# A change to a kernel

A Trainium2 kernel in raw Bass for eight cores. Each change is traced through the code before it is run; then its result is given, and at the end why.

## The inputs

The reference program's inputs, by name, type and shape, before any split over the cores:

~~~text
L0_attn_x: float32 [2, 2048, 256]
L0_attn_wq: float32 [256, 256]
L0_attn_bq: float32 [256]
L0_attn_wu: float32 [256, 256]
L0_attn_bu: float32 [256]
L0_ffn_ln_gamma: float32 [256]
L0_ffn_ln_beta: float32 [256]
L0_ffn_fc1_q: int32 [256, 1024]
L0_ffn_fc1_scales: float32 [2, 1024]
L0_ffn_fc1_bias: float32 [1024]
L0_ffn_fc2_q: int32 [1024, 256]
L0_ffn_fc2_scales: float32 [8, 256]
L0_ffn_fc2_bias: float32 [256]
~~~

## The kernel

This version passes the check below. Parts that the changes do not touch are left out, as marked.

~~~python
from contextlib import ExitStack
import numpy as np
import concourse.bass as bass
import concourse.mybir as mybir
F32 = mybir.dt.float32
F32R = mybir.dt.float32r
I32 = mybir.dt.int32
ALU = mybir.AluOpType
ACT = mybir.ActivationFunctionType
AX = mybir.AxisListType
NCORES = 8
P = 128
EMB = 256
HD = 16
CH = EMB // HD
ROWS = 512
GROUPS = ROWS // P
EH = EMB // P
PLACES = CH // EH
F = 1024
FC = F // P
# ... lines 22 to 27 left out
QT = 512
QS = P * CH // QT
VW = 32
# ... lines 31 to 38 stand in the diff
HALVES = 2 * CHUNKS
NEWTON = 3
FC1_UNITS = [("fc1", f, k) for f in range(FC) for k in range(EH)]
FC2_UNITS = [("fc2", h, f) for h in range(EH) for f in range(FC)]
UNITS = [("keys", 1), ("keys", 2), ("turn_h", 0), ("turn_h", 1), ("turn_q", 0), ("turn_q", 1), ("keys", 3)]\
    + FC1_UNITS[:3] + [("tops",)] + FC1_UNITS[3:] + [("turn_x", 0), ("turn_x", 1)] + FC2_UNITS
# ... lines 45 to 55 left out
    places, unit, projected = {}, 0, 0
    for i, (halves, before, chunks, behind) in enumerate(STEPS):
# ... lines 58 to 75 left out
WEIGHED_BEFORE = {n: chunks.start for halves, _, chunks, _ in STEPS for n in halves}
for n in range(RING, HALVES):
    assert (n - RING) // 2 < WEIGHED_BEFORE[n]
def build_program():
    nc = bass.Bass("TRN2", target_bir_lowering=False, num_devices=NCORES)
# ... lines 81 to 93 stand in the diff
        def sb(name, shape, dt=F32):
            return ctx.enter_context(nc.sbuf_tensor(name, shape, dt))
        def sem(name):
            return ctx.enter_context(nc.semaphore(name))
        with ExitStack() as early:
            w1_again = early.enter_context(nc.sbuf_tensor("w1_again", [P, EH * F], I32))
            w2_again = early.enter_context(nc.sbuf_tensor("w2_again", [P, FC * EMB], I32))
            w_lo = early.enter_context(nc.sbuf_tensor("w_lo", [P, FC * EMB], F32R))
            w1_int = early.enter_context(nc.sbuf_tensor("w1_int", [P, EH * F], I32))
            w2_int = early.enter_context(nc.sbuf_tensor("w2_int", [P, FC * EMB], I32))
            key_rows = early.enter_context(nc.sbuf_tensor("key_rows", [P, CH, 2 * COPIES, 2, HD], F32R))
            query_rows = early.enter_context(nc.sbuf_tensor("query_rows", [P, CH, 2, 2, HD], F32R))
            q0_hi = early.enter_context(nc.sbuf_tensor("q0_hi", [P, CH, HD], F32R))
            q0_lo = early.enter_context(nc.sbuf_tensor("q0_lo", [P, CH, HD], F32R))
        ring = sb("ring", [P, RING, 2 * QT])
        y_hi = sb("y_hi", [P, FC, ROWS], F32R)
        y_lo = sb("y_lo", [P, FC, ROWS], F32R)
        keys = sb("keys", [P, GROUPS, CH, P], F32R)
# ... lines 112 to 118 stand in the diff
        hT = sb("hT", [P, EH, ROWS])
        hT_hi = sb("hT_hi", [P, EH, ROWS], F32R)
        hT_lo = sb("hT_lo", [P, EH, ROWS], F32R)
        wq_sb = sb("wq_sb", [P, EH, EMB])
        wu_sb = sb("wu_sb", [P, EH, EMB])
# ... lines 124 to 129 stand in the diff
        own_diag = sb("own_diag", [P, LATER, P])
        q_sq = sb("q_sq", [P, GROUPS, EMB])
        y_tanh_sb = sb("y_tanh_sb", [P, 2, ROWS])
        y_sb = sb("y_sb", [P, 2, ROWS])
        y_pre = sb("y_pre", [P, 3, ROWS])
        u = sb("u", [P, EH, ROWS])
# ... lines 136 to 138 left out
        ones = sb("ones", [P, P])
# ... lines 140 to 142 left out
        ln_mv = sb("ln_mv", [P, GROUPS, 2])
        ln_half = sb("ln_half", [P, 2 * GROUPS])
        ln_rstd = sb("ln_rstd", [P, 2 * GROUPS])
# ... lines 146 to 156 left out
        res = sb("res", [P, 2, EH, P])
        acc_T = sb("acc_T", [P, QT])
        attn = sb("attn", [P, EH, P])
# ... lines 160 to 166 stand in the diff
        half_max = q_hi[:, 0, 0, :].bitcast(F32).rearrange("p (t h) -> p t h", h=2)
        row_max = q_hi[:, 0, 1, 0:CHUNKS].bitcast(F32)
# ... lines 169 to 171 left out
        gate = hn[:, :, :].rearrange("p g e -> p (g e)").rearrange("p (h n) -> p h n", h=EH)
# ... lines 173 to 178 left out
        bq_c, bu_c, gamma_c, beta_c, b2_c = (column(EH) for _ in range(5))
# ... lines 180 to 182 left out
        scores_ps = ctx.enter_context(nc.psum_tensor("scores", [P, SCORE_SLOTS * 2 * QT], F32))
        accs_ps = ctx.enter_context(nc.psum_tensor("accs", [P, 2 * QT], F32))
# ... lines 185 to 196 stand in the diff
        value_ones_ready = sem("value_ones_ready")
        x0_cols_loaded = sem("x0_cols_loaded")
# ... lines 199 to 204 stand in the diff
        first_centred = sem("first_centred")
        centred = sem("centred")
        ln_step = [sem("ln_first_step"), sem("ln_rest_step")]
        xn_ready = sem("xn_ready")
        hn_ready = sem("hn_ready")
        q_rows_ready = sem("q_rows_ready")
        q0_hi_ready = sem("q0_hi_ready")
        q0_lo_ready = sem("q0_lo_ready")
        key_hi_spread = [sem("key_hi_first_spread"), sem("key_hi_rest_spread")]
        key_lo_spread = [sem("key_lo_first_spread"), sem("key_lo_rest_spread")]
        query_hi_spread = sem("query_hi_spread")
# ... lines 216 to 222 stand in the diff
        stacked = [None] + [sem(f"stacked{g}") for g in range(1, GROUPS)]
        q_sq_ready = sem("q_sq_ready")
        values_ready = sem("values_ready")
# ... lines 226 to 271 left out
        def rows_of(g):
            return slice(g * P, (g + 1) * P)
# ... lines 274 to 281 left out
        def s_place(g, h):
            return acc_ps[g % 2][:, h * P:(h + 1) * P] if g < GROUPS - 1 else bank[h][:, 0:P]
# ... lines 284 to 290 stand in the diff
        def spread_queries(part, half):
            return query_rows[:, half * CH // 2:(half + 1) * CH // 2, part, :, :]
        def row_part(part, which):
            n = which.stop - which.start
# ... lines 295 to 304 stand in the diff
            sp.dma_start(wu_sb[:, :, :], wu_t).then_inc(late_loaded, 16)
            def stack(g, part, key_place, query_place):
                flat = part[:, g - 1, :, :].bitcast(F32)
                for copy in range(COPIES):
                    for place in key_place:
                        start = copy * K_ROWS + place * HD
                        sp.dma_start(keys[start:start + HD, g, :, :].bitcast(F32)
# ... lines 312 to 317 left out
            for g in range(1, GROUPS):
                sp.wait_ge(q_hi_ready, 1 if g < LATER else 2)
                stack(g, q_hi, (0, 2), (0, 1))
                sp.wait_ge(q_lo_ready, 1 if g < LATER else 2)
                stack(g, q_lo, (1, 3), (2, 3))
            def store(again):
                for g in range(GROUPS):
                    if g < GROUPS - 1:
                        sp.wait_ge(res_ready, again * (GROUPS - 1) + g + 1)
                    else:
                        sp.wait_ge(last_res_ready, EH * (again + 1))
# ... lines 329 to 335 left out
            sp.wait_ge(wide_ready, 1)
# ... lines 337 to 339 left out
            with sp.If(is_wide):
                sp.dma_start(w1_again[:, :], fc1_q).then_inc(w_loaded[0], 16)
                sp.dma_start(w2_again[:, :], fc2_q).then_inc(w_loaded[1], 16)
                sp.wait_ge(neg_ready, 2)
# ... lines 344 to 346 left out
                for b in range(2):
                    sp.wait_ge(stored[b], 2 * 16 * GROUPS // 2)
        @block.gpsimd
        def _(pool):
            pool.memset(ones[:, :], 1.0).then_inc(ones_ready, 1)
# ... lines 352 to 356 left out
            pool.memset(values[:, :, :, HD:VW], 1.0).then_inc(value_ones_ready, 1)
            pool.wait_ge(ones_ready, 1)
            pool.tensor_scalar(ones_r[:, :], ones[0:2, :], 1.0, 0.0, ALU.mult, ALU.add).then_inc(ones_r_ready, 1)
            def square(g):
                pool.wait_ge(values_ready, g + 1)
                pool.tensor_tensor(q_sq[:, g, :].rearrange("p (c d) -> p c d", d=HD), values[:, g, :, 0:HD],
                                   values[:, g, :, 0:HD], ALU.mult).then_inc(q_sq_ready, 1)
            def round_weights(n):
                pool.wait_ge(w_loaded[n], 16)
                pool.tensor_scalar((w1_hi, w2_hi)[n][:, :], (w1_int, w2_int)[n][:, :], -128.0, 1.0,
                                   ALU.add, ALU.mult).then_inc(w_hi_ready, 1)
            pool.wait_ge(q0_hi_ready, 1)
            for half in range(2):
                pool.tensor_scalar(spread_queries(0, half), q0_hi[:, half * CH // 2:(half + 1) * CH // 2, :].bitcast(F32).unsqueeze(2)
                                   .to_broadcast([P, CH // 2, 2, HD]), 1.0, 0.0, ALU.mult, ALU.add).then_inc(query_hi_spread, 1)
            pool.wait_ge(own_diag_ready, 1)
# ... lines 373 to 384 stand in the diff
                                 q_rows[:, g, :].rearrange("p (h d c) -> p h c d", h=EH, d=HD)).then_inc(values_ready, 1)
                square(g)
            for h in range(EH):
                pool.wait_ge(side_free, side_count(0, ("turn_h", h)))
                pool.tensor_scalar(hT_hi[:, h, :], hT[:, h, :], 1.0, 0.0, ALU.mult, ALU.add).then_inc(hT_hi_ready, 1)
# ... lines 390 to 396 stand in the diff
                    n = again * FC + f
                    pool.wait_ge(y_ready, n + 1)
                    pool.tensor_scalar(y_hi[:, f, :], y[f % 2], 1.0, 0.0, ALU.mult, ALU.add).then_inc(y_hi_ready, 1)
                    pool.wait_ge(y_hi_ready, n + 1)
                    pool.tensor_tensor(y_lo[:, f, :], y[f % 2], y_hi[:, f, :].bitcast(F32), ALU.subtract)\
# ... lines 402 to 410 left out
            def finish(again):
                for g in range(GROUPS - 1):
# ... lines 413 to 415 left out
                        pool.wait_ge(stored[g % 2], 16 * (again * 2 + g // 2))
# ... lines 417 to 423 stand in the diff
            pool.wait_ge(x_cols_loaded, 16)
# ... lines 425 to 428 left out
            with pool.If(is_wide):
                feed_forward(1)
                pool.wait_ge(gate_ready, 2 * GROUPS)
# ... lines 432 to 444 stand in the diff
            act.wait_ge(values_ready, 1)
            act.activation(q_sq[:, 0, :].rearrange("p (c d) -> p c d", d=HD), values[:, 0, :, 0:HD], ACT.Square)\
                .then_inc(q_sq_ready, 1)
            act.wait_ge(q0_lo_ready, 1)
            for half in range(2):
                act.activation(spread_queries(1, half), q0_lo[:, half * CH // 2:(half + 1) * CH // 2, :].bitcast(F32).unsqueeze(2)
# ... lines 451 to 459 stand in the diff
                if n >= 2:
# ... lines 461 to 489 left out
        @block.vector
# ... lines 491 to 496 stand in the diff
                dve.tensor_scalar(ln_rstd[:, part].bitcast(I32), ln_half[:, part].bitcast(I32), 1, None,
                                  ALU.logical_shift_right).then_inc(step, 1)
                yield
                dve.wait_ge(step, count + 1)
                dve.tensor_scalar(ln_rstd[:, part].bitcast(I32), ln_rstd[:, part].bitcast(I32), -1.0,
                                  RSQRT_GUESS, ALU.mult, ALU.add).then_inc(step, 1)
                yield
                count += 2
                for _ in range(NEWTON):
                    dve.wait_ge(step, count)
                    if last - first == 1:
                        dve.scalar_tensor_tensor(out=ln_tmp[:, part], in0=ln_rstd[:, part], scalar=ln_half[:, part],
                                                 in1=ln_rstd[:, part], op0=ALU.mult, op1=ALU.mult).then_inc(step, 1)
                        yield
                        count += 1
                    else:
                        dve.tensor_tensor(ln_tmp[:, part], ln_rstd[:, part], ln_rstd[:, part], ALU.mult).then_inc(step, 1)
                        yield
                        dve.wait_ge(step, count + 1)
                        dve.tensor_tensor(ln_tmp[:, part], ln_tmp[:, part], ln_half[:, part], ALU.mult).then_inc(step, 1)
                        yield
                        count += 2
                    dve.wait_ge(step, count)
                    dve.scalar_tensor_tensor(out=ln_rstd[:, part], in0=ln_tmp[:, part], scalar=1.5,
                                             in1=ln_rstd[:, part], op0=ALU.add, op1=ALU.mult).then_inc(step, 1)
                    yield
# ... lines 523 to 537 stand in the diff
                dve.wait_ge(x_loaded[0], 16)
                dve.bn_stats(stats[:, 0, :], x_in[:, 0, :]).then_inc(step, 1)
                dve.wait_ge(step, 1)
                dve.bn_aggr(ln_mv[:, 0, :], stats[:, 0, :]).then_inc(step, 1)
                dve.wait_ge(step, 2)
                dve.tensor_scalar(ln_half[:, 0:1], ln_mv[:, 0, 1:2], EPS, -0.5, ALU.add, ALU.mult).then_inc(step, 1)
                for _ in inverse_deviation(step, 3, 0, 1):
# ... lines 545 to 552 stand in the diff
                    dve.wait_ge(step, g)
# ... lines 554 to 559 stand in the diff
                dve.wait_ge(raw_saved, 1)
                for g in range(1, 3):
                    centre(g, q_rows[:, g, :])
                    yield
                dve.tensor_scalar(ln_half[:, 1:GROUPS], ln_mv[:, 1:GROUPS, 1], EPS, -0.5, ALU.add, ALU.mult).then_inc(step, 1)
                yield
                dve.tensor_scalar(ln_half[:, GROUPS:2 * GROUPS], ln_mv[:, :, 1], -0.5 * (1.0 + EPS), -0.5 * EPS * EPS,
                                  ALU.mult, ALU.add).then_inc(step, 1)
# ... lines 568 to 577 stand in the diff
                dve.tensor_reduce(length2[:, g, :], q_sq[:, g, :].rearrange("p (c d) -> p c d", d=HD), AX.X, ALU.add)\
                    .then_inc(length2_ready, 1)
            def own_tops(first, last):
                dve.wait_ge(length2_ready, last)
                dve.tensor_reduce(own_top[:, first:last], length2[:, first:last, :], AX.X, ALU.max).then_inc(own_top_ready, 1)
                dve.wait_ge(own_top_ready, min(first, 1) + 1)
# ... lines 584 to 586 left out
            def head_shifts(first, last, source):
                dve.tensor_reduce(head_top[:, first:last], source.rearrange("p (g n) -> p g n", n=P), AX.X, ALU.max)\
                    .then_inc(head_top_ready, 1)
                dve.wait_ge(head_top_ready, min(first, 1) + 1)
                dve.tensor_scalar(shift[:, first:last], head_top[:, first:last], -SCALE, None, ALU.mult)\
# ... lines 592 to 605 stand in the diff
                .then_inc(q0_lo_ready, 1)
            dve.wait_ge(q0_lo_ready, 1)
# ... lines 608 to 610 left out
            own_tops(0, 1)
            dve.wait_ge(key_bank_turned, 1)
# ... lines 613 to 622 stand in the diff
            def save_keys0(i):
                dve.wait_ge(side_in_psum, side_count(0, ("keys", i)))
# ... lines 625 to 628 left out
            def split_q(i):
                unit, first, last = ("turn_q", i), (0, 2)[i], (2, 3)[i]
                part = bank_of(0, unit)[:, 0:(last - first) * EMB].rearrange("p (g h n) -> p g h n", h=EH, n=P)
                dve.wait_ge(side_in_psum, side_count(0, unit))
                dve.tensor_copy(q_hi[:, first:last, :, :], part).then_inc(q_hi_ready, 1)
# ... lines 634 to 638 left out
            def halve_scales():
                dve.wait_ge(cols_loaded, 16)
                dve.tensor_scalar(b2_half[:, :], b2_c, 0.5, None, ALU.mult).then_inc(halves_ready, 1)
                dve.tensor_scalar(s2_quarter[:, :, :].rearrange("p h f -> p (h f)"), s2_c, 0.25, None, ALU.mult)\
                    .then_inc(halves_ready, 1)
            def turn_x(h):
# ... lines 645 to 647 left out
                dve.tensor_scalar(x_half[:, h, :], bank_of(0, unit), b2_half[:, h:h + 1], None, ALU.add).then_inc(side_free, 1)
            def turn_h(h):
                unit = ("turn_h", h)
                dve.wait_ge(side_in_psum, side_count(0, unit))
                dve.tensor_scalar(hT[:, h, :], bank_of(0, unit), gamma_c[:, h:h + 1], beta_c[:, h:h + 1],
                                  ALU.mult, ALU.add).then_inc(side_free, 1)
# ... lines 654 to 689 left out
            def normalise(again, g):
# ... lines 691 to 705 left out
                for k in range(EH):
                    mine = slice(k * blocks, (k + 1) * blocks)
                    dve.wait_ge(rden_ready, EH * n + k + 1)
                    dve.tensor_tensor(attn[:, k, :].rearrange("p (s m d) -> p s m d", m=2, d=HD),
                                      tokens[:, mine, 0:HD].rearrange("p (m s) d -> p s m d", m=2),
                                      rden[:, mine].rearrange("p (m s) -> p s m", m=2).unsqueeze(3)
                                      .to_broadcast([P, blocks // 2, 2, HD]), ALU.mult).then_inc(attn_ready, 1)
                if n:
                    dve.wait_ge(s_in_psum, EH * n)
                for k in range(EH):
                    dve.wait_ge(attn_ready, EH * n + k + 1)
                    dve.transpose(attn_T[:, k, :], attn[:, k, :]).then_inc(attn_T_ready, 1)
            def save_s(again, g):
# ... lines 719 to 726 left out
                for h in range(EH):
                    dve.wait_ge(s_in_psum, EH * n + h + 1)
                    s_part, bias = s_place(g, h), bu_c[:, h:h + 1]
                    if g < GROUPS - 1:
                        dve.tensor_scalar(s_cols[:, g, h, :], s_part, bias, None, ALU.add).then_inc(s_saved, 1)
                    else:
                        dve.scalar_tensor_tensor(out=s_cols[:, g, h, :], in0=s_part, scalar=bias, in1=gate[:, h, rows_of(g)],
                                                 op0=ALU.add, op1=ALU.mult).then_inc(s_saved, 1)
# ... lines 735 to 741 stand in the diff
                    dve.wait_ge(w_hi_ready, part + 1)
                    dve.tensor_reduce(w_top[:, part:part + 1], (w1_hi, w2_hi)[part][:, :].bitcast(F32), AX.X, ALU.max,
# ... lines 744 to 748 left out
                dve.tensor_scalar(excess[:, 0:2], w_top[:, :], 1.0 / EXACT_INTEGER, None, ALU.mult).then_inc(excess_ready, 1)
# ... lines 750 to 753 left out
            def side(unit):
# ... lines 755 to 772 left out
                if unit in FC1_UNITS[EH + 1::EH]:
                    hidden(0, which[0] - 1)
# ... lines 775 to 783 stand in the diff
                    own_tops(1, GROUPS)
                if unit == ("fc2", 1, 0):
# ... lines 786 to 811 left out
            dve.tensor_reduce(excess_all[:, :], acc_ps[0][0:1, 0:P], AX.X, ALU.max).then_inc(excess_ready, 1)
# ... lines 813 to 817 left out
            with dve.If(is_wide):
# ... lines 819 to 844 left out
                dve.tensor_scalar(neg_hi[:, :], score_ps[2][0:CHUNKS, 0:P], -1.0, None, ALU.mult).then_inc(neg_ready, 1)
                dve.tensor_scalar(neg[:, :], score_ps[2][0:CHUNKS, 0:P], -1.0, None, ALU.mult).then_inc(row_max_turned, 1)
                dve.wait_ge(row_max_turned, 2)
                dve.wait_ge(neg_ready, 1)
                dve.tensor_tensor(neg_lo[:, :], neg[:, :], neg_hi[:, :].bitcast(F32), ALU.subtract).then_inc(neg_ready, 1)
# ... lines 850 to 853 left out
        def _(pe):
            def turn_q(g, place):
                for h in range(EH):
                    mm = pe.transpose(place[:, h * P:(h + 1) * P], q_rows[:, g, h * P:(h + 1) * P], ident[:, :])
                return mm
            def keep_warm(place, times):
                for _ in range(times):
                    pe.matmul(place[:, 0:P], ones[:, :], ones[:, :], start=True, stop=True)
            def turn_queries0(i):
                for c in range(4 * i, 4 * i + 4):
                    mm = pe.transpose(query_bank[i][:, (c % 4) * P:(c % 4 + 1) * P], query_rows[:, 2 * c:2 * c + 2, :, :, :]
                                      .bitcast(F32).rearrange("p c l r d -> p (c l r d)"), ident[:, :])
                mm.then_inc(query_bank_turned, 1)
            def turn_keys0(i):
                for t in range(4 * i, 4 * i + 4):
                    mm = pe.transpose(key_bank[i][:, (t % 4) * P:(t % 4 + 1) * P], key_rows[:, t, :, :, :].bitcast(F32)
                                      .rearrange("p r l d -> p (r l d)"), ident[:, :])
                return mm
            def head_tops(first, last, place):
                mm = pe.matmul(place, ones[:, :], own_diag[:, 0:last - first, :].rearrange("p g n -> p (g n)"),
                               start=True, stop=True)
# ... lines 875 to 892 stand in the diff
            pe.wait_ge(ident_ready, 2)
# ... lines 894 to 900 left out
            head_tops(0, 1, top0_ps).then_inc(tops_in_psum, 1)
# ... lines 902 to 904 left out
            def side(again, unit):
                n = INDEX[unit]
                place = acc_ps[1 if again else (HEAD_OF_SIDE[n] + 1) % 2]
                done = side_count(again, unit)
# ... lines 909 to 914 left out
                def side_is_free():
                    if done > 1:
                        pe.wait_ge(side_free, done - 1)
# ... lines 918 to 923 left out
                if kind == "keys":
# ... lines 925 to 929 left out
                    mm = turn_keys0(which[0])
                elif kind == "turn_q":
# ... lines 932 to 934 left out
                    for i, g in enumerate(groups):
                        mm = turn_q(g, place[:, i * EMB:(i + 1) * EMB])
                elif kind in ("turn_h", "turn_x"):
# ... lines 938 to 940 left out
                    for g in range(GROUPS):
                        mm = pe.transpose(place[:, g * P:(g + 1) * P], rows[:, g, h * P:(h + 1) * P], ident[:, :])
                elif kind == "tops":
                    pe.wait_ge(own_diag_ready, GROUPS)
                    side_is_free()
                    mm = head_tops(1, GROUPS, place[:, 0:LATER * P])
                elif kind == "fc1":
# ... lines 948 to 953 left out
                    for i, (w, lo) in enumerate(zip(w1, parts)):
                        mm = pe.matmul(place, w[:, k * F + f * P:k * F + (f + 1) * P], (hT_hi, hT_lo)[lo][:, k, :],
                                       start=(i == 0), stop=(i == len(parts) - 1))
                else:
# ... lines 958 to 963 left out
                    for i, (w, lo) in enumerate(zip(w2, parts)):
                        mm = pe.matmul(place, w[:, f * EMB + h * P:f * EMB + (h + 1) * P], (y_hi, y_lo)[lo][:, f, :],
                                       start=(i == 0), stop=(i == len(parts) - 1))
                mm.then_inc(side_in_psum, 1)
            def score(target, t, h, shifted):
                g, c = divmod(t, CH)
                for b in range(COPIES):
                    half = slice(b * K_ROWS, (b + 1) * K_ROWS)
                    mm = pe.matmul(target[:, b * QT:(b + 1) * QT], keys[half, g, c, :],
                                   queries[half, g, 4 * h:4 * h + 4, :].rearrange("p c n -> p (c n)"),
                                   start=True, stop=not shifted)
                if shifted:
                    for b in range(COPIES):
                        mm = pe.matmul(target[:, b * QT:(b + 1) * QT], ones_r[:, :], shift_rows(g)[:, b, 4 * h:4 * h + 4, :],
                                       start=False, stop=True)
                return mm
            def score_half(again, n):
                t, h = divmod(n, 2)
                g, c = divmod(t, CH)
                if not again and g == 0:
# ... lines 984 to 990 stand in the diff
                    pe.wait_ge(stacked[g], 16 * STACKS)
                if n >= SCORE_SLOTS:
                    pe.wait_ge(exped, again * HALVES + n - SCORE_SLOTS + 1)
                score(score_ps[n % SCORE_SLOTS], t, h, again).then_inc(scored, 1)
            def weigh(again, t):
                g, c = divmod(t, CH)
                if c == 0:
                    if not again:
                        pe.wait_ge(values_ready, g + 1)
                        if g == 0:
                            pe.wait_ge(value_ones_ready, 1)
                            pe.wait_ge(raw_saved, 1)
# ... lines 1003 to 1007 left out
                for q in range(QS):
                    mm = pe.matmul(acc_ps[g % 2][q * VW:(q + 1) * VW, :], values[:, g, c, :],
                                   ring[:, (2 * t + q // 2) % RING, q % 2 * QT:(q % 2 + 1) * QT], start=(c == 0), stop=(c == CH - 1),
                                   skip_group_check=True)
                if c == CH - 1:
                    mm.then_inc(pv_done, 1)
            def project(again, g):
                pe.wait_ge(late_loaded, 16)
                n = group_count(again, g)
                if g < GROUPS - 1:
# ... lines 1018 to 1020 left out
                    for h in range(EH):
                        for k in range(EH):
                            mm = pe.matmul(s_place(g, h), wu_sb[:, k, h * P:(h + 1) * P], attn_T[:, k, :],
                                           start=(k == 0), stop=(k == EH - 1))
                    mm.then_inc(s_in_psum, EH)
                else:
                    for k in range(EH):
                        pe.wait_ge(attn_T_ready, EH * n + k + 1)
                        for h in range(EH):
                            mm = pe.matmul(s_place(g, h), wu_sb[:, k, h * P:(h + 1) * P], attn_T[:, k, :],
                                           start=(k == 0), stop=(k == EH - 1))
                            if k == EH - 1:
                                mm.then_inc(s_in_psum, 1)
# ... lines 1034 to 1039 left out
                        side(again, what)
            def attention(again):
# ... lines 1042 to 1047 stand in the diff
                    side_at(again, i, True)
                if not again:
                    pe.wait_ge(side_free, SIDE)
# ... lines 1051 to 1057 stand in the diff
            is_wide = pe.value_load(wide[0:1, 0:1])
            with pe.If(is_wide):
                pe.wait_ge(s_saved, EH * GROUPS)
                pe.wait_ge(w_lo_ready, 1)
                for unit in FC1_UNITS:
# ... lines 1063 to 1066 left out
                for t in range(CHUNKS):
                    for h in range(2):
                        if t:
                            pe.wait_ge(rowmax_reduced, 2 * t + h - 1)
                        score(score_ps[h], t, h, False).then_inc(rowmax_scored, 1)
                pe.wait_ge(row_max_ready, 1)
                pe.transpose(score_ps[2][0:CHUNKS, 0:P], row_max[:, :], ident[:, :]).then_inc(row_max_turned, 1)
# ... lines 1074 to 1078 left out
def kernel(L0_attn_x, L0_attn_wq, L0_attn_bq, L0_attn_wu, L0_attn_bu, L0_ffn_ln_gamma, L0_ffn_ln_beta,
# ... lines 1080 to 1083 left out
    def by_place(a):
        a = np.asarray(a)
        return a.reshape(a.shape[:-1] + (EH, PLACES, HD)).swapaxes(-1, -2).reshape(a.shape)
    shape = L0_attn_x.shape
    x = np.asarray(L0_attn_x).reshape(NCORES, ROWS, EMB)
    wq_t = by_place(np.asarray(L0_attn_wq).T).reshape(EH, P, EMB).transpose(1, 0, 2)
    wu_t = np.asarray(L0_attn_wu).T.reshape(EH, 2, EH, 2, HD, EMB).transpose(1, 0, 3, 4, 2, 5).reshape(P, EH, EMB)
    fc1_q = np.asarray(L0_ffn_fc1_q).reshape(EH, P, F).transpose(1, 0, 2).reshape(P, EH * F)
    fc2_q = np.asarray(L0_ffn_fc2_q).reshape(FC, P, EMB).transpose(1, 0, 2).reshape(P, FC * EMB)
    s1 = np.asarray(L0_ffn_fc1_scales).reshape(EH, FC, P).transpose(2, 1, 0).reshape(P, FC * EH)
    s2 = np.asarray(L0_ffn_fc2_scales).reshape(FC, EH, P).transpose(2, 1, 0).reshape(P, EH * FC)
# ... lines 1095 to 1106 stand in the diff
    return np.ascontiguousarray(np.concatenate(rows, axis=0).reshape(shape))
~~~

## The check

Each version is built for the chip and then run in the instruction-level simulator with its race detector on. The run must end, and the outputs must be finite and agree with the reference within bounds. A version can fail by a data race, a semaphore race, a deadlock, NaN or inf, wrong values, a read of memory that it has not written, or a refusal by the build. The simulator fills memory that was never written with NaN and refuses most reads of bytes that still belong to an earlier tile.

## Change 1, to the kernel above

~~~diff
--- before.py
+++ after.py
@@ -31,8 +31,8 @@
 K_ROWS = 4 * HD
 COPIES = P // K_ROWS
 LATER = GROUPS - 1
-WARM = (9, 18)
-REST_STEPS = (2, 7)
+WARM = (8, 7, 18)
+REST_STEPS = (22, 7)
 RING = 6
 SCORE_SLOTS = 3
 CHUNKS = GROUPS * CH
@@ -81,13 +81,14 @@
     def dram(name, shape, dt=F32, kind="ExternalInput"):
         return nc.dram_tensor(name, shape, dt, kind=kind).ap()
     n_columns = 5 * EH + FC + FC * EH + EH * FC
-    x_rows = dram("x_rows", [GROUPS, P, EMB])
-    x_cols = dram("x_cols", [EH, P, ROWS])
+    x_rows = dram("x_rows", [P, GROUPS, EMB])
+    x_cols = dram("x_cols", [P, GROUPS, EH * P])
     wq_t = dram("wq_t", [P, EH, EMB])
     wu_t = dram("wu_t", [P, EH, EMB])
     fc1_q = dram("fc1_q", [P, EH * F], I32)
     fc2_q = dram("fc2_q", [P, FC * EMB], I32)
     columns = dram("columns", [P, n_columns])
+    bq_row = dram("bq_row", [1, EMB])
     bq_rows = dram("bq_rows", [P, EMB])
     out_cols = dram("out_cols", [EH, P, ROWS], kind="ExternalOutput")
     with ExitStack() as ctx:
@@ -112,7 +113,7 @@
         queries = sb("queries", [P, GROUPS, PLACES, P], F32R)
         values = sb("values", [P, GROUPS, CH, VW])
         x_in = sb("x_in", [P, GROUPS, EMB])
-        xT = sb("xT", [P, EH, ROWS])
+        xT = sb("xT", [P, GROUPS, EH, P])
         xn = sb("xn", [P, GROUPS, EMB])
         hn = sb("hn", [P, GROUPS, EMB])
         x_half = sb("x_half", [P, EH, ROWS])
@@ -124,6 +125,7 @@
         w1_hi = sb("w1_hi", [P, EH * F], F32R)
         w2_hi = sb("w2_hi", [P, FC * EMB], F32R)
         cols = sb("cols", [P, n_columns])
+        bq_sb = sb("bq_sb", [1, EMB])
         q_hi = sb("q_hi", [P, LATER, EH, P], F32R)
         q_lo = sb("q_lo", [P, LATER, EH, P], F32R)
         q_rows = sb("q_rows", [P, GROUPS, EMB])
@@ -160,7 +162,8 @@
         attn_T = sb("attn_T", [P, EH, P])
         minus_ones = attn[:, 0, :]
         minus_w_sum = acc_T[:, 0:EMB]
-        bq_bc = attn_T[:, :, :].rearrange("p h n -> p (h n)")
+        minus_w_sum_by_place = attn_T[:, :, :].rearrange("p h n -> p (h n)")
+        bq_bc = acc_T[:, EMB:2 * EMB]
         y_tanh = [y_tanh_sb[:, b, :] for b in range(2)]
         y = [y_sb[:, b, :] for b in range(2)]
         s_cols = hT[:, :, :].rearrange("p h n -> p (h n)").rearrange("p (g h n) -> p g h n", h=EH, n=P)
@@ -185,12 +188,13 @@
         score_ps = [scores_ps[:, i * 2 * QT:(i + 1) * 2 * QT] for i in range(SCORE_SLOTS)]
         acc_ps = [accs_ps[:, 0:QT], accs_ps[:, QT:2 * QT]]
         bank = [scores_ps[:, i * QT:(i + 1) * QT] for i in range(2 * SCORE_SLOTS)]
-        x_loaded = [sem(f"x_loaded{g}") for g in range(GROUPS)]
-        wq_loaded = [sem(f"wq_loaded{k}") for k in range(EH)]
+        x_loaded = [sem("x_first_loaded"), sem("x_rest_loaded")]
+        wq_loaded = sem("wq_loaded")
         cols_loaded = sem("cols_loaded")
         w_loaded = [sem("w1_loaded"), sem("w2_loaded")]
         late_loaded = sem("late_loaded")
         bq_loaded = sem("bq_loaded")
+        bq_rows_loaded = sem("bq_rows_loaded")
         ident_ready = sem("ident_ready")
         ones_ready = sem("ones_ready")
         ones_r_ready = sem("ones_r_ready")
@@ -199,6 +203,8 @@
         x_cols_loaded = sem("x_cols_loaded")
         minus_ones_ready = sem("minus_ones_ready")
         w_sum_in_psum = sem("w_sum_in_psum")
+        bq_in_psum = sem("bq_in_psum")
+        w_sum_by_place = sem("w_sum_by_place")
         w_sum_saved = sem("w_sum_saved")
         raw_in_psum = sem("raw_in_psum")
         raw_saved = sem("raw_saved")
@@ -216,7 +222,7 @@
         query_lo_spread = sem("query_lo_spread")
         query_bank_turned = sem("query_bank_turned")
         key_bank_turned = sem("key_bank_turned")
-        queries0_ready = [sem("queries0_first_ready"), sem("queries0_rest_ready")]
+        queries0_ready = sem("queries0_ready")
         keys0_ready = sem("keys0_ready")
         q_hi_ready = sem("q_hi_ready")
         q_lo_ready = sem("q_lo_ready")
@@ -284,7 +290,7 @@
         query_bank = [bank[4], bank[5]]
         key_bank = [bank[2], acc_ps[1], acc_ps[1], acc_ps[1]]
         raw_ps = [bank[0][:, 0:EMB], acc_ps[0][:, 0:EMB], acc_ps[0][:, EMB:2 * EMB], acc_ps[1][:, 0:EMB]]
-        w_sum_ps, top0_ps = bank[1][:, 0:EMB], bank[3][:, 0:P]
+        w_sum_ps, bq_ps, top0_ps = bank[1][:, 0:EMB], bank[3][:, EMB:2 * EMB], bank[3][:, 0:P]
         FIRST_KEYS, REST_KEYS = slice(0, 4), slice(4, CH)
         def spread_keys(part, which):
             return key_rows[:, which, :, part, :]
@@ -295,10 +301,11 @@
             return (q0_hi, q0_lo)[part][:, which, :].bitcast(F32).unsqueeze(2).to_broadcast([P, n, 2 * COPIES, HD])
         @block.sync
         def _(sp):
-            sp.dma_start(x_in[:, 0, :], x_rows[0]).then_inc(x_loaded[0], 16)
-            sp.dma_start(wq_sb[:, 0, :], wq_t[:, 0, :]).then_inc(wq_loaded[0], 16)
-            for g in range(1, GROUPS):
-                sp.dma_start(x_in[:, g, :], x_rows[g]).then_inc(x_loaded[g], 16)
+            sp.dma_start(x_in[:, 0, :], x_rows[:, 0, :]).then_inc(x_loaded[0], 16)
+            sp.dma_start(wq_sb[:, :, :], wq_t).then_inc(wq_loaded, 16)
+            sp.dma_start(x_in[:, 1:GROUPS, :], x_rows[:, 1:GROUPS, :]).then_inc(x_loaded[1], 16)
+            sp.wait_ge(x_loaded[1], 16)
+            sp.dma_start(bq_bc, bq_rows).then_inc(bq_rows_loaded, 16)
             sp.dma_start(cols[:, :], columns).then_inc(cols_loaded, 16)
             sp.dma_start(w1_int[:, :], fc1_q).then_inc(w_loaded[0], 16)
             sp.dma_start(w2_int[:, :], fc2_q).then_inc(w_loaded[1], 16)
@@ -373,12 +380,6 @@
             pool.tensor_scalar(spread_keys(0, REST_KEYS), row_part(0, REST_KEYS), 1.0, 0.0, ALU.mult, ALU.add)\
                 .then_inc(key_hi_spread[1], 1)
             round_weights(0)
-            def normalise_rows(dst, first, done):
-                for g in range(GROUPS):
-                    pool.tensor_scalar(dst[:, g, :], x_in[:, g, :], ln_mv[:, g, 0:1], ln_rstd[:, first + g:first + g + 1],
-                                       ALU.subtract, ALU.mult).then_inc(done, 1)
-            pool.wait_ge(ln_step[1], 2 * LATER + 2 + 2 + 3 * NEWTON)
-            normalise_rows(hn, GROUPS, hn_ready)
             for g in range(1, GROUPS):
                 pool.wait_ge(q_rows_ready, g)
                 pool.tensor_copy(values[:, g, :, 0:HD].rearrange("p (c h) d -> p h c d", h=EH),
@@ -390,7 +391,6 @@
                 pool.wait_ge(hT_hi_ready, h + 1)
                 pool.tensor_tensor(hT_lo[:, h, :], hT[:, h, :], hT_hi[:, h, :].bitcast(F32), ALU.subtract)\
                     .then_inc(hT_lo_ready, 1)
-            normalise_rows(xn, 0, xn_ready)
             round_weights(1)
             def feed_forward(again):
                 for f in range(FC):
@@ -417,7 +417,7 @@
                     pool.tensor_tensor(res[:, g % 2, :, :], s_cols[:, g, :, :], gate[:, :, rows_of(g)], ALU.mult)\
                         .then_inc(gated, 1)
                     pool.wait_ge(gated, again * (GROUPS - 1) + g + 1)
-                    pool.tensor_tensor(res[:, g % 2, :, :], res[:, g % 2, :, :], xT[:, :, rows_of(g)], ALU.add)\
+                    pool.tensor_tensor(res[:, g % 2, :, :], res[:, g % 2, :, :], xT[:, g, :, :], ALU.add)\
                         .then_inc(res_ready, 1)
             feed_forward(0)
             pool.wait_ge(gate_ready, GROUPS)
@@ -432,13 +432,14 @@
                 finish(1)
         @block.scalar
         def _(act):
-            act.dma_start(xT[:, :, rows_of(0)], x_cols[:, :, rows_of(0)].rearrange("h p n -> p h n")).then_inc(x0_cols_loaded, 16)
-            act.dma_start(wq_sb[:, 1, :], wq_t[:, 1, :]).then_inc(wq_loaded[1], 16)
-            act.dma_start(xT[:, :, P:ROWS], x_cols[:, :, P:ROWS].rearrange("h p n -> p h n")).then_inc(x_cols_loaded, 16)
-            act.dma_start(bq_bc, bq_rows).then_inc(bq_loaded, 16)
+            act.dma_start(xT[:, 0, :, :].rearrange("p h n -> p (h n)"), x_cols[:, 0, :]).then_inc(x0_cols_loaded, 16)
+            act.dma_start(bq_sb[:, :], bq_row).then_inc(bq_loaded, 16)
+            act.dma_start(xT[:, 1:GROUPS, :, :].rearrange("p g h n -> p g (h n)"), x_cols[:, 1:GROUPS, :]).then_inc(x_cols_loaded, 16)
             act.wait_ge(ones_ready, 1)
             act.activation(warm_exp[:, :], ones[:, 0:1], ACT.Exp)
             act.wait_ge(w_sum_in_psum, 1)
+            act.activation(minus_w_sum_by_place.rearrange("p (c h d) -> p c h d", h=EH, d=HD),
+                           w_sum_ps.rearrange("p (h d c) -> p c h d", h=EH, d=HD), ACT.Copy).then_inc(w_sum_by_place, 1)
             act.activation(minus_w_sum, w_sum_ps, ACT.Copy).then_inc(w_sum_saved, 1)
             act.wait_ge(q0_hi_ready, 1)
             act.activation(spread_keys(0, FIRST_KEYS), row_part(0, FIRST_KEYS), ACT.Copy).then_inc(key_hi_spread[0], 1)
@@ -451,9 +452,10 @@
                                .to_broadcast([P, CH // 2, 2, HD]), ACT.Copy).then_inc(query_lo_spread, 1)
             act.wait_ge(raw_in_psum, 3)
             act.activation(q_rows[:, 1:3, :].rearrange("p g e -> p (g e)"), acc_ps[0], ACT.Copy).then_inc(raw_saved, 1)
-            act.wait_ge(query_bank_turned, 1)
-            act.activation(queries[:, 0, 0:4, :].rearrange("p c n -> p (c n)"), query_bank[0], ACT.Copy)\
-                .then_inc(queries0_ready[0], 1)
+            for i in range(2):
+                act.wait_ge(query_bank_turned, i + 1)
+                act.activation(queries[:, 0, i * 4:(i + 1) * 4, :].rearrange("p c n -> p (c n)"), query_bank[i], ACT.Copy)\
+                    .then_inc(queries0_ready, 1)
             def tanh(again, f):
                 n = again * FC + f
                 act.wait_ge(side_free, side_count(again, ("fc1", f, EH - 1)))
@@ -491,6 +493,7 @@
         def _(dve):
             by_place = "p (h d c) -> p c h d"
             rows_by_place = "p (c h) d -> p c h d"
+            flat_by_place = "p (c h d) -> p c h d"
             def inverse_deviation(step, count, first, last):
                 part = slice(first, last)
                 dve.wait_ge(step, count)
@@ -523,15 +526,18 @@
                     count += 1
             def centre_first():
                 dve.wait_ge(raw_in_psum, 1)
-                dve.wait_ge(w_sum_saved, 1)
-                dve.scalar_tensor_tensor(out=raw_ps[0], in0=minus_w_sum, scalar=ln_mv[:, 0, 0:1], in1=raw_ps[0],
+                dve.wait_ge(w_sum_by_place, 1)
+                dve.scalar_tensor_tensor(out=q_rows[:, 0, :].rearrange(flat_by_place, h=EH, d=HD),
+                                         in0=minus_w_sum_by_place.rearrange(flat_by_place, h=EH, d=HD), scalar=ln_mv[:, 0, 0:1],
+                                         in1=raw_ps[0].rearrange(by_place, h=EH, d=HD),
                                          op0=ALU.mult, op1=ALU.add).then_inc(first_centred, 1)
             def centre(g, raw):
                 dve.scalar_tensor_tensor(out=q_rows[:, g, :], in0=minus_w_sum, scalar=ln_mv[:, g, 0:1], in1=raw,
                                          op0=ALU.mult, op1=ALU.add).then_inc(centred, 1)
-            def scaled(out, layout):
-                return dve.scalar_tensor_tensor(out=out, in0=raw_ps[0].rearrange(layout, h=EH, d=HD),
-                                                scalar=ln_rstd[:, 0:1], in1=bq_bc.rearrange(layout, h=EH, d=HD),
+            def scaled(out):
+                return dve.scalar_tensor_tensor(out=out.rearrange(rows_by_place, h=EH),
+                                                in0=q_rows[:, 0, :].rearrange(flat_by_place, h=EH, d=HD),
+                                                scalar=ln_rstd[:, 0:1], in1=bq_ps.rearrange(by_place, h=EH, d=HD),
                                                 op0=ALU.mult, op1=ALU.add)
             def first_norm():
                 step = ln_step[0]
@@ -545,8 +551,8 @@
                     pass
             def rest_norm():
                 step = ln_step[1]
+                dve.wait_ge(x_loaded[1], 16)
                 for g in range(1, GROUPS):
-                    dve.wait_ge(x_loaded[g], 16)
                     dve.bn_stats(stats[:, g, :], x_in[:, g, :]).then_inc(step, 1)
                     yield
                 for g in range(1, GROUPS):
@@ -554,6 +560,7 @@
                     dve.bn_aggr(ln_mv[:, g, :], stats[:, g, :]).then_inc(step, 1)
                     yield
                 dve.wait_ge(step, 2 * LATER)
+                dve.wait_ge(w_sum_saved, 1)
                 dve.wait_ge(raw_in_psum, GROUPS)
                 centre(3, raw_ps[3])
                 yield
@@ -568,10 +575,18 @@
                 yield
                 yield from inverse_deviation(step, 2 * LATER + 2, 1, 2 * GROUPS)
                 dve.wait_ge(step, 2 * LATER + 2 + 2 + 3 * NEWTON)
+                dve.wait_ge(bq_rows_loaded, 16)
                 for g in range(1, GROUPS):
                     dve.wait_ge(centred, LATER)
                     dve.scalar_tensor_tensor(out=q_rows[:, g, :], in0=q_rows[:, g, :], scalar=ln_rstd[:, g:g + 1], in1=bq_bc,
                                              op0=ALU.mult, op1=ALU.add).then_inc(q_rows_ready, 1)
+                    yield
+                yield from normalise_rows(hn, GROUPS, hn_ready)
+                yield from normalise_rows(xn, 0, xn_ready)
+            def normalise_rows(dst, first, done):
+                for g in range(GROUPS):
+                    dve.tensor_scalar(dst[:, g, :], x_in[:, g, :], ln_mv[:, g, 0:1], ln_rstd[:, first + g:first + g + 1],
+                                      ALU.subtract, ALU.mult).then_inc(done, 1)
                     yield
             def lengths(g):
                 dve.wait_ge(q_sq_ready, g + 1)
@@ -592,14 +607,12 @@
                     .then_inc(shift_ready, 1)
             first_norm()
             rest = rest_norm()
-            for _ in range(REST_STEPS[0]):
-                next(rest)
             centre_first()
             dve.wait_ge(first_centred, 1)
             dve.wait_ge(ln_step[0], 3 + 2 + 2 * NEWTON)
-            dve.wait_ge(bq_loaded, 16)
-            scaled(q0_hi[:, :, :].rearrange(rows_by_place, h=EH), by_place).then_inc(q0_hi_ready, 1)
-            scaled(values[:, 0, :, 0:HD].rearrange(rows_by_place, h=EH), by_place).then_inc(values_ready, 1)
+            dve.wait_ge(bq_in_psum, 1)
+            scaled(q0_hi[:, :, :]).then_inc(q0_hi_ready, 1)
+            scaled(values[:, 0, :, 0:HD]).then_inc(values_ready, 1)
             dve.wait_ge(q0_hi_ready, 1)
             dve.wait_ge(values_ready, 1)
             dve.tensor_tensor(q0_lo[:, :, :], values[:, 0, :, 0:HD], q0_hi[:, :, :].bitcast(F32), ALU.subtract)\
@@ -613,10 +626,8 @@
             dve.tensor_copy(keys[:, 0, FIRST_KEYS, :].rearrange("p c n -> p (c n)"), key_bank[0]).then_inc(keys0_ready, 1)
             dve.wait_ge(tops_in_psum, 1)
             head_shifts(0, 1, top0_ps)
-            dve.wait_ge(query_bank_turned, 2)
-            dve.tensor_copy(queries[:, 0, 4:8, :].rearrange("p c n -> p (c n)"), query_bank[1]).then_inc(queries0_ready[1], 1)
             dve.tensor_copy(spread_keys(1, REST_KEYS), row_part(1, REST_KEYS)).then_inc(key_lo_spread[1], 1)
-            for _ in range(REST_STEPS[1]):
+            for _ in range(REST_STEPS[0]):
                 next(rest)
             def bank_of(again, unit):
                 return acc_ps[1 if again else (HEAD_OF_SIDE[INDEX[unit]] + 1) % 2]
@@ -735,7 +746,7 @@
                 if g == GROUPS - 1:
                     for h in range(EH):
                         dve.wait_ge(s_saved, EH * n + h + 1)
-                        dve.tensor_tensor(res[:, g % 2, h, :], s_cols[:, g, h, :], xT[:, h, rows_of(g)], ALU.add)\
+                        dve.tensor_tensor(res[:, g % 2, h, :], s_cols[:, g, h, :], xT[:, g, h, :], ALU.add)\
                             .then_inc(last_res_ready, 1)
             def excesses(part):
                 if part < 2:
@@ -775,9 +786,11 @@
                 if unit == ("fc2", 0, 1):
                     hidden(0, FC - 1)
                 if unit == ("keys", 1):
-                    for _ in rest:
-                        pass
+                    for _ in range(REST_STEPS[1]):
+                        next(rest)
                     halve_scales()
+                if unit in FC1_UNITS:
+                    next(rest, None)
                 if unit == ("turn_q", 1):
                     for q in range(1, GROUPS):
                         lengths(q)
@@ -875,18 +888,19 @@
                 return mm
             def raw(g):
                 for k in range(EH):
-                    if g == 0:
-                        pe.wait_ge(wq_loaded[k], 16)
-                    mm = pe.matmul(raw_ps[g], xT[:, k, rows_of(g)], wq_sb[:, k, :], start=(k == 0), stop=(k == EH - 1))
+                    mm = pe.matmul(raw_ps[g], xT[:, g, k, :], wq_sb[:, k, :], start=(k == 0), stop=(k == EH - 1))
                 mm.then_inc(raw_in_psum, 1)
             pe.wait_ge(ones_ready, 1)
             keep_warm(bank[4], WARM[0])
             pe.wait_ge(minus_ones_ready, 1)
-            pe.wait_ge(x0_cols_loaded, 16)
-            raw(0)
+            pe.wait_ge(wq_loaded, 16)
             for k in range(EH):
                 mm = pe.matmul(w_sum_ps, minus_ones, wq_sb[:, k, :], start=(k == 0), stop=(k == EH - 1))
             mm.then_inc(w_sum_in_psum, 1)
+            pe.wait_ge(x0_cols_loaded, 16)
+            raw(0)
+            pe.wait_ge(bq_loaded, 16)
+            pe.matmul(bq_ps, ones[0:1, :], bq_sb[:, :], start=True, stop=True).then_inc(bq_in_psum, 1)
             pe.wait_ge(x_cols_loaded, 16)
             for g in range(1, GROUPS):
                 raw(g)
@@ -984,7 +998,7 @@
                     if c % 4 == 0 and h == 0:
                         pe.wait_ge(keys0_ready, c // 4 + 1)
                     if t == 0:
-                        pe.wait_ge(queries0_ready[h], 1)
+                        pe.wait_ge(queries0_ready, h + 1)
                     if n == 1:
                         pe.wait_ge(head_top_ready, 1)
                 elif not again and c == 0 and h == 0:
@@ -1042,6 +1056,9 @@
                 for i, (halves, _, chunks, _) in enumerate(STEPS):
                     for n in halves:
                         score_half(again, n)
+                        if n == SCORE_SLOTS - 1 and not again:
+                            pe.wait_ge(raw_saved, 1)
+                            keep_warm(acc_ps[0], WARM[1])
                     side_at(again, i, False)
                     for t in chunks:
                         weigh(again, t)
@@ -1051,7 +1068,7 @@
                     pe.wait_ge(s_saved, EH * (GROUPS - 1))
                     pe.wait_ge(excess_ready, 6)
                     pe.transpose(acc_ps[0][0:1, 0:P], excess_top[:, :], ident[:, :]).then_inc(check_in_psum, 1)
-                keep_warm(score_ps[2], WARM[1])
+                keep_warm(score_ps[2], WARM[2])
                 project(again, GROUPS - 1)
             attention(0)
             pe.wait_ge(wide_ready, 1)
@@ -1095,12 +1112,13 @@
     columns = np.concatenate([halves(by_place(L0_attn_bq)), halves(L0_attn_bu), halves(L0_ffn_ln_gamma),
                               halves(L0_ffn_ln_beta), halves(L0_ffn_fc2_bias), halves(L0_ffn_fc1_bias), s1, s2], axis=1)
     shared = {"wq_t": wq_t, "wu_t": wu_t, "fc1_q": fc1_q, "fc2_q": fc2_q, "columns": columns,
-              "bq_rows": np.broadcast_to(by_place(L0_attn_bq), (P, EMB))}
+              "bq_row": by_place(L0_attn_bq).reshape(1, EMB), "bq_rows": np.broadcast_to(by_place(L0_attn_bq), (P, EMB))}
     shared = {name: np.ascontiguousarray(a) for name, a in shared.items()}
     in_maps = []
     for core in range(NCORES):
-        in_maps.append({"x_rows": np.ascontiguousarray(x[core].reshape(GROUPS, P, EMB)),
-                        "x_cols": np.ascontiguousarray(x[core].T.reshape(EH, P, ROWS)), **shared})
+        in_maps.append({"x_rows": np.ascontiguousarray(x[core].reshape(GROUPS, P, EMB).swapaxes(0, 1)),
+                        "x_cols": np.ascontiguousarray(x[core].T.reshape(EH, P, GROUPS, P).transpose(1, 2, 0, 3)
+                                                     .reshape(P, GROUPS, EH * P)), **shared})
     nc = build_program()
     done = run_bass_kernel_spmd(nc, in_maps, core_ids=list(range(NCORES)))
     rows = [done.results[core]["out_cols"].reshape(EMB, ROWS).T for core in range(NCORES)]
~~~

### Trace

1. Hunks in order.
- Constants: `WARM` gets three entries; `REST_STEPS` becomes (22, 7).
- DRAM: `x_rows` [P, GROUPS, EMB], `x_cols` [P, GROUPS, EH*P], new `bq_row`.
- SBUF: `xT` becomes [P, GROUPS, EH, P]; new `bq_sb` [1, 256]; `attn_T` now holds `minus_w_sum_by_place`; `bq_bc` moves to `acc_T[:, 256:512]`.
- Semaphores: `x_loaded` has two entries; `wq_loaded` and `queries0_ready` become single; `bq_rows_loaded`, `bq_in_psum`, `w_sum_by_place` are new.
- PSUM: `bq_ps` is bank[3] columns 256 to 511, beside `top0_ps`.
- Sync: fewer, larger loads, and a wait on `x_loaded[1]`.
- Pool: loses `normalise_rows`; `finish` reindexes `xT`.
- Scalar: new loads, second copy of the weight sum, both query banks.
- Vector: `centre_first`, `scaled`, `rest_norm`, row normalisation, step counts.
- PE: weight sum before `raw(0)`, bias matmul, warm matmuls in `acc_ps[0]`.
- Host: layouts.

2. Layouts. Host `x[core].T.reshape(EH, P, GROUPS, P).transpose(1, 2, 0, 3)` gives (p, g, h, n), which is `xT[:, g, k, :]` as `raw`, `finish` and the last residual read it. `swapaxes(0, 1)` gives (p, g, e) for `x_rows`. `by_place` yields column order (h, d, c). `bq_row`, `raw_ps[0]` and `w_sum_ps` share that order. The new scalar copy reads `p (h d c) -> p c h d` and writes `p (c h d) -> p c h d`, and `q_rows[:, 0, :]` is written and read in (c h d). `scaled` combines it with `bq_ps` viewed by (h d c). All four views are [P, 8, 2, 16], so the values match.

3. Operand legality. `centre_first` has `in0` in SBUF and `in1` in PSUM; `scaled` likewise. The Trainium skill's PSUM page allows a VectorE instruction at most one tensor input from PSUM, and each has one. Would `raw_ps[0]` plus `bq_ps` have met in one instruction? No, because the centred row now goes to `q_rows[:, 0, :]`. The bias matmul takes `ones[0:1, :]` and `bq_sb[:, :]`, one contraction row, 256 columns, inside one bank. `ones_ready` and `bq_loaded` are waited for.

4. Bank 3. The bias matmul writes it; the vector reads it after `bq_in_psum`. The next printed writer is `head_tops(0, 1, top0_ps)`, whose `start=True` clears only bits. Could it collide with `scaled`? `own_diag` for group 0 follows `own_tops(0, 1)`, which follows `lengths` from `values`, which `scaled` writes. The wait before head_tops falls in omitted lines, but its data cannot exist earlier. Score n = 1 in bank 3 waits for `head_top_ready`, so reads of both halves precede it.

5. Banks 0 and 1. Scalar reads bank 1 twice while PE writes bank 0, then bank 3. The vector reads bank 0 after `raw_in_psum` 1, when PE moves to bank 3 and the accumulator banks. Score n = 0 waits for `queries0_ready` (a later scalar instruction) and `keys0_ready` (a later vector one), so those reads are finished.

6. Query banks. Scalar now loops: wait `query_bank_turned` 1, copy bank 4; wait 2, copy bank 5. PE at t = 0 waits `queries0_ready` 1 for h = 0 and 2 for h = 1. n = 2 writes banks 4 and 5 after n = 1 has waited for 2. One engine increments in FIFO order, so no threshold is met by the wrong copy. The vector loses its wait for 2, but also loses the read.

7. Generator by hand. Yields: 3 stats, 3 aggregates (6), centre 3 (7), centres 1 and 2 (9), two `ln_half` (11), two shift steps (13), and 3 Newton trips of 3 (22). The first 22 steps stop there. The next 7, at ("keys", 1), are 3 `q_rows` and 4 `hn`, reaching 29. The remaining 4 `xn` go one per FC1 unit; 16 units exist and `next(rest, None)` tolerates exhaustion. Does `ln_step[1]` reach its wait? 6 + 2 + 2 + 9 = 19, equal to `2 * LATER + 2 + 2 + 3 * NEWTON`.

8. Deadlock by moving normalisation to vector? `turn_h` follows ("keys", 1) and ("keys", 2) in UNITS, and `hn` is issued in the first of these. `turn_x` follows all FC1 units, so `xn` is issued earlier. The 22 early steps need `raw_in_psum` 4 and `raw_saved`, which PE and scalar produce without any side unit. Pool's removed `ln_step[1]` wait guarded only its own reads of `x_in`, `ln_mv` and `ln_rstd`; those reads moved to the vector, which waits for 19 and has `x_loaded[1]`.

9. `acc_T` and `attn_T`. The `bq_rows` DMA fills the second half of `acc_T`; `bq_rows_loaded` precedes the three reads. Could group 0's normalisation overwrite either half first? Group 0 scores at c = 8 need `keys0_ready` 3, from `save_keys0(2)`, which the vector issues after the `q_rows` reads. Group 0's `pv_done` is therefore later. `centre` waits `w_sum_saved`; `centre_first` waits `w_sum_by_place`. The `attn_T` overwrite is later still.

10. `acc_ps[1]`. `centre(3)` still reads it before keys 1 is saved. PE's wait before rewriting it is in omitted lines that the change does not touch, and centre 3 remains the first `centred` increment.

11. `keep_warm(acc_ps[0], WARM[1])` after n = 2. The scalar's read is closed by `pe.wait_ge(raw_saved, 1)`. Vector centres for groups 1 and 2 read the SBUF copy. Sides during group 0 use `acc_ps[1]`. Would it overwrite a running accumulation? Only if chunk 0 were weighed in a step before n = 2; the construction of STEPS is omitted. When it comes before, `start=(c == 0)` overwrites each quadrant.

12. Space. `bq_sb` adds 1 KiB per partition. Printed tensors come to about 204 KiB (56 for ring with `y_hi` and `y_lo`, 48 keys and queries, 8 values, the rest at most 8 each), against about 208. Several allocations are omitted, so the total cannot be formed; the margin is small and remains a risk.

13. Weighing. No printed line gives a race, a wrong count or a cycle. The riskiest new access is the warm write to `acc_ps[0]`, closed against the scalar read by `pe.wait_ge(raw_saved, 1)`, with step order unseen; second is the 1 KiB of SBUF. The forecast is that this version passes.

Verdict before the run: it passes the check (chance of passing: 77 in 100).

### Result

The version passed the check.

## Why change 1 passed

A near version failed with a data race:

~~~text
PsumBankConflict: PSUM bank conflict (core 0): DVE READ(scores) and the earlier Activation READ(scores) both use PSUM bank 1, partitions 0-31, and nothing orders them: the earlier instruction is Activation instruction #6 and engine DVE is only synchronized with Activation instructions through #5.
Prior Instruction I-318 : ACT Activation out=[dt.float32@acc_T_set:[[512, 128], [1, 512]]] in=[dt.float32@scores_set+512:[[3072, 128], [1, 512]], 0, 1, 0] func=ActivationFunctionType.Copy  update:S[w_sum_saved]++1
[cut]
~~~

From that version to this one (the hunks that bear on the fault; 5 others are left out):

~~~diff
--- before.py
+++ after.py
@@ -289,5 +291,5 @@
         key_bank = [bank[2], acc_ps[1], acc_ps[1], acc_ps[1]]
         raw_ps = [bank[0][:, 0:EMB], acc_ps[0][:, 0:EMB], acc_ps[0][:, EMB:2 * EMB], acc_ps[1][:, 0:EMB]]
-        w_sum_ps, bq_ps, top0_ps = bank[1][:, 0:EMB], bank[1][:, EMB:2 * EMB], bank[3][:, 0:P]
+        w_sum_ps, bq_ps, top0_ps = bank[1][:, 0:EMB], bank[3][:, EMB:2 * EMB], bank[3][:, 0:P]
         FIRST_KEYS, REST_KEYS = slice(0, 4), slice(4, CH)
         def spread_keys(part, which):
@@ -438,6 +441,5 @@
             act.activation(minus_w_sum_by_place.rearrange("p (c h d) -> p c h d", h=EH, d=HD),
                            w_sum_ps.rearrange("p (h d c) -> p c h d", h=EH, d=HD), ACT.Copy).then_inc(w_sum_by_place, 1)
-            act.wait_ge(bq_in_psum, 1)
-            act.activation(acc_T[:, :], bank[1], ACT.Copy).then_inc(w_sum_saved, 1)
+            act.activation(minus_w_sum, w_sum_ps, ACT.Copy).then_inc(w_sum_saved, 1)
             act.wait_ge(q0_hi_ready, 1)
             act.activation(spread_keys(0, FIRST_KEYS), row_part(0, FIRST_KEYS), ACT.Copy).then_inc(key_hi_spread[0], 1)
@@ -898,5 +901,4 @@
             raw(0)
             pe.wait_ge(bq_loaded, 16)
-            pe.wait_ge(w_sum_by_place, 1)
             pe.matmul(bq_ps, ones[0:1, :], bq_sb[:, :], start=True, stop=True).then_inc(bq_in_psum, 1)
             pe.wait_ge(x_cols_loaded, 16)
~~~

The easiest place to break is the bias row in PSUM. VectorE reads `bq_ps` in `scaled` once `bq_in_psum` is 1, while ScalarE may still be copying the weight sum out of bank 1. The line that keeps this right is `bq_ps` set to `bank[3][:, EMB:2 * EMB]`: ScalarE reads only bank 1 (`w_sum_ps`), VectorE reads banks 0 and 3, and PE's bias matmul writes bank 3.

In the near version `bq_ps` was `bank[1][:, EMB:2 * EMB]`, and ScalarE copied all of `bank[1]` into `acc_T` after waiting for `bq_in_psum`. The same count released VectorE. The message names that copy (I-318, Activation #6) and says VectorE was synchronized only through #5, likely the `w_sum_by_place` copy that `centre_first` waits for. The cut VectorE instruction is likely the first `scaled`.

The rule is from the message and the PSUM page: two engines on one bank and quadrant conflict, reads against reads and disjoint columns included. The page reports an error and wrong data on trn2 for such pairs; this pair on a chip is not run.

With the bias in bank 3, the matmul can drop `pe.wait_ge(w_sum_by_place, 1)`. Later, `top0_ps` enters bank 3 only after `own_diag`, which depends on what `scaled` writes.

The trace in hindsight. The forecast was right. Steps 4 and 5 decided it: they put ScalarE's reads in bank 1 and VectorE's in banks 0 and 3, though neither says that two reads alone conflict. One step is false: step 12's "about 204 KiB"; the named printed tensors with `bq_sb` come to about 205.3 KiB, leaving about 2.7 KiB of 208. The other counts hold: 22, then 7, then 4 yields, and 19 for `ln_step[1]`. Steps 4, 9, 10 and 11 rest partly on left-out lines (the wait before `head_tops`, `save_keys0`, the reuse of `acc_ps[1]`, STEPS). The result settles, for the build and simulator, the doubts over SBUF space and over the warm matmuls in `acc_ps[0]`.

To carry over. When a new matmul output is placed in a spare half of a PSUM bank, list every engine that reads or writes that bank at that time, reads included, and check that each two accesses by different engines to one quadrant of that bank are ordered, even if their columns are disjoint.
